# A change to a kernel

A Trainium2 kernel in Tile. Each change is traced through the code before it is run; then its result is given, and at the end why.

## The inputs

From the reference program:

~~~python
kernel_name = 'mk_conv_attn_hybrid_d2_conv_nhwc256_ae8ea6'
~~~

The reference program's inputs, by name, type and shape:

~~~text
x: float32 [4, 32, 96, 256]
L0_conv_t_in_w: float32 [1024, 256]
L0_conv_t_conv_w: float32 [512, 4]
L0_conv_t_conv_b: float32 [512]
L0_conv_t_xproj_w: float32 [48, 512]
L0_conv_t_dt_w: float32 [512, 16]
L0_conv_t_dt_b: float32 [512]
L0_conv_t_A_log: float32 [512, 16]
L0_conv_t_D: float32 [512]
L0_conv_t_out_w: float32 [256, 512]
L0_conv_d_in_w: float32 [1024, 256]
L0_conv_d_conv_w: float32 [512, 4]
L0_conv_d_conv_b: float32 [512]
L0_conv_d_xproj_w: float32 [48, 512]
L0_conv_d_dt_w: float32 [512, 16]
L0_conv_d_dt_b: float32 [512]
L0_conv_d_A_log: float32 [512, 16]
L0_conv_d_D: float32 [512]
L0_conv_d_out_w: float32 [256, 512]
L1_attn_Wt: float32 [256, 32]
L1_attn_Wx: float32 [256, 32]
L1_attn_bh: float32 [32]
L1_attn_Wa: float32 [32, 1]
L1_attn_ba: float32 [1]
L1_ffn_W_gat: float32 [256, 16]
L1_ffn_att_src: float32 [4, 4]
L1_ffn_att_dst: float32 [4, 4]
L1_ffn_b_gat: float32 [16]
L1_ffn_ln_gamma: float32 [16]
L1_ffn_ln_beta: float32 [16]
L1_ffn_W1: float32 [4, 256, 512]
L1_ffn_b1: float32 [4, 512]
L1_ffn_W2: float32 [4, 512, 256]
L1_ffn_b2: float32 [4, 256]
L1_ffn_edge_index: int32 [2, 1048576]
~~~

## The kernel

This version passes the check below. Parts that the changes do not touch are left out, as marked.

~~~python
from contextlib import ExitStack
from itertools import chain
import concourse.bass as bass
import concourse.tile as tile
from concourse import bass_isa, mybir
from concourse._compat import with_exitstack
F32 = mybir.dt.float32
I32 = mybir.dt.int32
U16 = mybir.dt.uint16
BF16 = mybir.dt.bfloat16
AF = mybir.ActivationFunctionType
ALU = mybir.AluOpType
AX = mybir.AxisListType
PSUM = bass.MemoryType.PSUM
P = 128
B, NV, S, C = 4, 32, 96, 256
TOK = NV * S
M = B * TOK
NT = TOK // P
KC = C // P
DI, DS, DR, DCONV = 512, 16, 16, 4
EC = DI // P
GN_G = 32
T = 384
# ... lines 25 to 31 stand in the diff
NQT = P // QU
KQ = TOK // NQT
# ... lines 34 to 40 stand in the diff
HF = HEADS * NEXP
NE = 1048576
EW = NE // P
E1, G1 = 128, 16
EU, EG = 32, 2
NH = M // P
VALID = 1 << 14
ROW = HEADS + HF
class Layer0:
    def __init__(self, ctx, tc, ident, a, x1):
        self.nc = nc = tc.nc
# ... lines 52 to 63 stand in the diff
        nc, wk, ps, const = self.nc, self.wk, self.ps, self.const
        gavg = const.tile([P, P], F32, tag="gavg", name="gavg")
        nc.sync.dma_start(gavg, self.a["gavg"])
        eps = const.tile([P, 1], F32, tag="eps", name="eps")
        nc.vector.memset(eps, 1e-5)
        self.gm = const.tile([P, KC, B], F32, tag="gm", name="gm")
        self.gr = const.tile([P, KC, B], F32, tag="gr", name="gr")
        HB = TOK // 2
        NB = HB // 512
        for b in range(B):
            gm = self.gm[:, :, b]
            mv = wk.tile([P, KC, 2], F32, tag="gmv", name="gmv")
            gv = wk.tile([P, KC], F32, tag="gv", name="gv")
# ... lines 77 to 83 stand in the diff
                nc.vector.bn_aggr(mv[:, k, :], stats.rearrange("p i n s -> p (i n s)"))
            pg = ps.tile([P, T], F32, tag="pp", name="pg")
            nc.tensor.matmul(pg[:, :KC], gavg, mv[:, :, 0], start=True, stop=True)
            nc.vector.tensor_copy(gm, pg[:, :KC])
            nc.vector.tensor_tensor(gv, mv[:, :, 0], gm, ALU.subtract)
            nc.vector.tensor_tensor(gv, gv, gv, ALU.mult)
            nc.vector.tensor_tensor(gv, gv, mv[:, :, 1], ALU.add)
            pg2 = ps.tile([P, T], F32, tag="pp", name="pg2")
# ... lines 92 to 289 stand in the diff
        self.ident, self.x1, self.x2, self.xn2T = ident, x1, x2, xn2T
        self.tab_s, self.tab_a = tab_s, tab_a
        pool = lambda name, bufs, **k: ctx.enter_context(tc.tile_pool(name=name, bufs=bufs, **k))
        const = self.const = pool("atc", 1)
        self.rows, self.th, self.wk = pool("atr", 2), pool("atb", TH_BUFS), pool("atw", 1)
        self.ps_e = pool("ate", PE_BUFS, space=PSUM)
        self.ps_v = pool("atv", PV_BUFS, space=PSUM)
        def load(name, shape, ap):
            t = const.tile(shape, F32, tag=name, name=name)
            nc.sync.dma_start(t, ap)
            return t
        self.wt = load("wt_rep", [P, KC, P], a["wt_rep"].rearrange("(k p) m -> p k m", p=P))
        self.wx = load("wx_rep", [P, KC, P], a["wx_rep"].rearrange("(k p) m -> p k m", p=P))
        self.bh = load("bh_rep", [P, 1], a["bh_rep"])
# ... lines 304 to 310 left out
        self.sel = const.tile([P, QU], F32, tag="sel", name="sel")
        nc.vector.tensor_tensor(self.sel, ident[:, :QU], ident[:, QU:2 * QU], ALU.add)
        for q in range(2, P // QU):
            nc.vector.tensor_tensor(self.sel, self.sel, ident[:, q * QU:(q + 1) * QU], ALU.add)
        self.state = [{} for _ in range(B)]
# ... lines 316 to 322 stand in the diff
    def inverse_roots(self, mv):
        rs = self.rows.tile([P, NT], F32, tag="lrs", name="lrs")
        self.nc.scalar.activation(rs, mv[:, :, 1], AF.Sqrt, bias=self.eps)
        self.nc.vector.reciprocal(rs, rs)
        return rs
    def normalized(self, to, of, mv, rs, n):
        self.nc.vector.tensor_scalar(to, of, mv[:, n, 0:1], rs[:, n:n + 1], ALU.subtract, ALU.mult)
    def statistics(self, mv, n, row):
        st = self.wk.tile([P, 6], F32, tag="lst", name="lst", bufs=2)
        self.nc.vector.bn_stats(st, row)
        self.nc.vector.bn_aggr(mv[:, n, :], st)
    def transposed(self, rows):
        t = self.wk.tile([P, KC, CT * P], F32, tag="xTc", name="xTc")
        pt = self.psum("pt")
        for k in range(KC):
            for i in range(CT):
                c0 = (k * CT + i) * P
                self.nc.tensor.transpose(pt[:, c0:c0 + P], rows[:, i, k * P:(k + 1) * P], self.ident)
        self.nc.vector.tensor_copy(t.rearrange("p k x -> p (k x)"), pt)
        return t
    def keys(self, b):
# ... lines 344 to 420 stand in the diff
        t, u = n // NU, n % NU
        if u == 0:
            s["mx"] = self.wk.tile([P, NU], F32, tag="mx", name="mx", bufs=3)
            s["pvs"] = self.wk.tile([P, NU, C + 1], F32, tag="pvs", name="pvs")
        mx, pvs = s["mx"], s["pvs"]
        nb = self.wk.tile([P, 1], F32, tag="nb", name="nb", bufs=2)
        pes = pe[:, :, :KQ // 2]
        nc.vector.tensor_reduce(mx[:, u:u + 1], pes, AX.XY, ALU.max)
        nc.vector.tensor_tensor(mx[:, u:u + 1], mx[:, u:u + 1], self.ba, ALU.add)
        nc.vector.tensor_tensor(nb, self.ba, mx[:, u:u + 1], ALU.subtract)
        pr = self.wk.tile([P, KQ], F32, tag="pr", name="pr")
        nc.scalar.activation(pr.rearrange("p (j x) -> p j x", j=2), pes, AF.Exp, bias=nb,
                             accum_out=pvs[:, u, C:])
        NK = KQ // P
        pT = self.wk.tile([P, NK, P], F32, tag="pT", name="pT")
        def turn(i0, i1):
            pt = self.psum("ptw")
            for i in range(i0, i1):
                nc.tensor.transpose(pt[:, (i - i0) * P:(i - i0 + 1) * P], pr[:, i * P:(i + 1) * P],
                                    self.ident)
            nc.vector.tensor_copy(pT[:, i0:i1, :].rearrange("p i x -> p (i x)"),
                                  pt[:, :(i1 - i0) * P])
        def values():
            pv = self.psum("pv")
            for i in range(NK):
# ... lines 446 to 455 stand in the diff
        NU = P // QU
        f = self.wk.tile([P, NU], F32, tag="f", name="f", bufs=2)
        x = self.wk.tile([P, C], F32, tag="x", name="x", bufs=2)
        row0 = b * TOK + t * P
        src = self.x1[b].rearrange("v s c -> (v s) c")[t * P:(t + 1) * P, :]
        def factors():
# ... lines 462 to 470 left out
        def factors2():
# ... lines 472 to 476 left out
        def together():
            sf = self.wk.tile([P, NU, QU], F32, tag="sf", name="sf")
            po = self.psum("po")
            for u in range(NU):
# ... lines 481 to 503 stand in the diff
                    nc.tensor.matmul(ph[:, i * HF:(i + 1) * HF], xT[:, k, i * P:(i + 1) * P],
                                     self.wg[:, k, :], start=(k == 0), stop=(k == KC - 1))
            hb = self.wk.tile([P, CT, ROW], F32, tag="hb", name="hb")
            db = self.wk.tile([P, CT, HEADS], F32, tag="db", name="db")
            nc.vector.tensor_copy(hb[:, :, HEADS:],
                                  ph[:, :CT * HF].rearrange("p (n f) -> p n f", f=HF))
            tmp = self.wk.tile([P, CT, HF], F32, tag="gtmp", name="gtmp")
            for rep, dst in ((self.asr, hb), (self.adr, db)):
                nc.vector.tensor_tensor(tmp, hb[:, :, HEADS:],
                                        rep.unsqueeze(1).to_broadcast([P, CT, HF]), ALU.mult)
                nc.vector.tensor_reduce(dst[:, :, 0:HEADS],
                                        tmp.rearrange("p n (h x) -> p n h x", x=NEXP),
# ... lines 516 to 553 stand in the diff
    move = p.tile([P, EW], U16, tag="move", name="move")
    count = p.tile([P, 1], F32, tag="count", name="count")
    nc.vector.tensor_scalar(bit, keep, -1.0, 1.0, ALU.mult, ALU.add)
    nc.vector.tensor_tensor_scan(move, bit, bit, 0.0, ALU.add, ALU.max)
# ... lines 558 to 568 left out
def steps_of(nc, p, count, name):
    most = p.tile([P, 1], F32, tag=f"m_{name}", name=f"m_{name}")
    steps = p.tile([P, 1], I32, tag=f"s_{name}", name=f"s_{name}")
# ... lines 572 to 574 left out
def graph_gates(tc, a, tab_s, tab_a, tab_d, gates):
    nc = tc.nc
    with ExitStack() as ctx:
        const = ctx.enter_context(tc.tile_pool(name="gc", bufs=1))
        def load(name, n):
            t = const.tile([P, n], F32, tag=name, name=name)
            nc.sync.dma_start(t, a[name])
            return t
# ... lines 583 to 604 left out
        acc = const.tile([P, NH, ROW], F32, tag="acc", name="acc")
# ... lines 606 to 629 left out
        with ExitStack() as ectx:
# ... lines 631 to 634 left out
            with tc.tile_pool(name="ge", bufs=2) as p:
# ... lines 636 to 647 left out
            with tc.tile_pool(name="g1", bufs=3) as p, \
                    tc.tile_pool(name="g1p", bufs=1, space=PSUM) as ps:
# ... lines 650 to 711 left out
        with tc.tile_pool(name="gf", bufs=1) as p:
# ... lines 713 to 767 left out
def experts(tc, a, x2, xn2T, gates, out):
    nc = tc.nc
    FC = FF // P
    TB = 512
    NQ = TB // P
    with ExitStack() as ctx:
        const = ctx.enter_context(tc.tile_pool(name="fc", bufs=1))
        io = ctx.enter_context(tc.tile_pool(name="fi", bufs=2))
        hp = ctx.enter_context(tc.tile_pool(name="fh", bufs=2))
        ps_h = ctx.enter_context(tc.tile_pool(name="fp", bufs=4, space=PSUM))
        ps_o = ctx.enter_context(tc.tile_pool(name="fo", bufs=4, space=PSUM))
# ... lines 779 to 794 left out
                h = hp.tile([P, FC, TB], F32, tag="h1", name="h1")
# ... lines 796 to 802 left out
                    po = ps_o.tile([P, TB], F32, tag="po", name="po3")
# ... lines 804 to 815 left out
    dram = ctx.enter_context(tc.tile_pool(name="dram", bufs=1, space=bass.MemoryType.DRAM))
    x1 = [dram.tile([NV, S, C], F32, tag=f"x1_{b}", name=f"x1_{b}") for b in range(B)]
    x2 = dram.tile([M, C], F32, tag="x2", name="x2")
# ... lines 819 to 823 left out
    ident = keep.tile([P, P], F32, tag="ident", name="ident")
# ... lines 825 to 884 left out
~~~

## The check

Each version is built for the chip and then run in the instruction-level simulator with its race detector on. The run must end, and the outputs must be finite and agree with the reference within bounds. A version can fail by a data race, a semaphore race, a deadlock, NaN or inf, wrong values, a read of memory that it has not written, or a refusal by the build. The simulator fills memory that was never written with NaN and refuses most reads of bytes that still belong to an earlier tile. Tile gives a tile its slot at its first write; tiles of one tag take their slots in the order in which the code first writes them, while other ready work may be reordered; a deadlock over slots is found when the kernel is built.

## Change 1, to the kernel above

~~~diff
--- before.py
+++ after.py
@@ -25,7 +25,7 @@
 NF = DR + 2 * DS
 SG = 4
 SB = 2
-PP_BUFS, PY_BUFS, DA_BUFS = 1, 1, 3
+DA_BUFS = 3
 U_ATT = 32
 R_ATT = P // U_ATT
 QU = 32
@@ -34,7 +34,6 @@
 LAG = 2
 CT = 2
 TH_BUFS, PE_BUFS, PV_BUFS = 3, 1, 1
-SPREAD = 0.95
 JB = 512
 NJ = TOK // JB
 HEADS, NEXP, FF = 4, 4, 512
@@ -52,12 +51,12 @@
         self.ident, self.a, self.x1 = ident, a, x1
         pool = lambda name, bufs, **k: ctx.enter_context(tc.tile_pool(name=name, bufs=bufs, **k))
         self.const, self.wk, self.st = pool("l0c", 1), pool("l0w", 1), pool("l0s", 2)
-        self.ps, self.ps_y = pool("l0p", PP_BUFS, space=PSUM), pool("l0y", PY_BUFS, space=PSUM)
+        self.ps, self.ps_u = pool("l0p", 1, space=PSUM), pool("l0u", 1, space=PSUM)
         self.dram = pool("l0d", 1, space=bass.MemoryType.DRAM)
         ps_a = pool("l0a", 1, space=PSUM)
         self.dA = [ps_a.tile([P, 512], F32, tag=f"dA{i}", name=f"dA{i}") for i in range(DA_BUFS)]
         self.turn = 0
-        self.xt = [self.dram.tile([KC, P, NV, S], F32, tag="xt", name="xt", bufs=2)
+        self.xt = [self.dram.tile([KC, P, NV, S], F32, tag="xt", name="xt", bufs=3)
                    for _ in range(B)]
         self.group_norm()
     def group_norm(self):
@@ -77,7 +76,7 @@
             for k in range(KC):
                 stats = wk.tile([P, 2, NB, 6], F32, tag="gst", name="gst")
                 for i in range(2):
-                    xs = self.st.tile([P, HB], F32, tag="h", name="xs")
+                    xs = wk.tile([P, HB], F32, tag="dt", name="xs", bufs=2)
                     nc.sync.dma_start(xs, self.a["xT"][k * P:(k + 1) * P, b, i * HB:(i + 1) * HB])
                     for j in range(NB):
                         nc.vector.bn_stats(stats[:, i, j, :], xs[:, j * 512:(j + 1) * 512])
@@ -92,198 +91,366 @@
             nc.tensor.matmul(pg2[:, :KC], gavg, gv, start=True, stop=True)
             nc.scalar.activation(self.gr[:, :, b], pg2[:, :KC], AF.Sqrt, bias=eps)
         nc.vector.reciprocal(self.gr, self.gr)
-    def weights(self, w, name, keys, bufs=1):
-        nc, t = self.nc, {}
-        def load(key, shape, ap, bufs=bufs):
-            if key in keys:
-                t[key] = self.const.tile(shape, F32, tag=f"w_{key}", name=f"{name}_{key}", bufs=bufs)
-                nc.sync.dma_start(t[key], ap)
+    def weights(self, way, keys, bufs=1):
+        nc, t, w = self.nc, {}, self.a[way]
         w_in = w["in_wT"].rearrange("(k p) e -> p k e", p=P)
-        load("in_x", [P, KC, DI], w_in[:, :, :DI])
-        load("in_z", [P, KC, DI], w_in[:, :, DI:])
-        load("conv", [P, EC, DCONV], w["conv_w"].rearrange("(c p) k -> p c k", p=P))
-        load("convb", [P, EC], w["conv_b"])
-        load("xproj", [P, EC, NF], w["xproj_wT"].rearrange("(c p) f -> p c f", p=P))
-        load("dt", [DR, DI], w["dt_wT"])
-        load("dtb", [P, EC], w["dt_b"])
-        load("A", [P, EC, DS], w["A_log"].rearrange("(c p) s -> p c s", p=P))
-        load("D", [P, EC], w["D"])
-        load("out", [P, EC, C], w["out_wT"].rearrange("(c p) d -> p c d", p=P))
-        if "A" in keys:
-            nc.scalar.activation(t["A"], t["A"], AF.Exp)
-            nc.vector.tensor_scalar(t["A"], t["A"], -1.0, None, ALU.mult)
-        for key in ("xproj", "D", "out"):
-            if key in keys:
-                nc.vector.tensor_scalar(t[key], t[key], 0.5, None, ALU.mult)
-        if "xproj" in keys:
-            b = t["xproj"][:, :, DR:DR + DS]
-            nc.vector.tensor_scalar(b, b, 0.5, None, ALU.mult)
+        aps = {
+            "in_x": ([P, KC, DI], w_in[:, :, :DI]),
+            "in_z": ([P, KC, DI], w_in[:, :, DI:]),
+            "conv": ([P, EC, DCONV], w["conv_w"].rearrange("(c p) k -> p c k", p=P)),
+            "convb": ([P, EC], w["conv_b"]),
+            "xproj": ([P, EC, NF], w["xproj_wT"].rearrange("(c p) f -> p c f", p=P)),
+            "dt": ([DR, DI], w["dt_wT"]),
+            "dtb": ([P, EC], w["dt_b"]),
+            "A": ([P, EC, DS], w["A_log"].rearrange("(c p) s -> p c s", p=P)),
+            "D": ([P, EC], w["D"]),
+            "out": ([P, EC, C], w["out_wT"].rearrange("(c p) d -> p c d", p=P)),
+        }
+        for key in keys:
+            shape, ap = aps[key]
+            t[key] = self.const.tile(shape, F32, tag=f"w_{key}", name=f"{way}_{key}", bufs=bufs)
+            nc.sync.dma_start(t[key], ap)
         return t
-    def front(self, b, way, i, blk):
+    def scale_front(self, t):
+        nc, x = self.nc, t["xproj"]
+        nc.vector.tensor_scalar(x, x, 0.5, None, ALU.mult)
+        nc.vector.tensor_scalar(x[:, :, DR:DR + DS], x[:, :, DR:DR + DS], 0.5, None, ALU.mult)
+    def scale_states(self, t):
+        nc = self.nc
+        nc.scalar.activation(t["A"], t["A"], AF.Exp)
+        nc.vector.tensor_scalar(t["A"], t["A"], -1.0, None, ALU.mult)
+        nc.vector.tensor_scalar(t["D"], t["D"], 0.5, None, ALU.mult)
+    def front(self, blk):
         nc, wk, ps = self.nc, self.wk, self.ps
-        L, ns = (S, T // NV) if way == "t" else (NV, T // NV)
-        blk.update(b=b, way=way, i=i, L=L)
-        if i == 0:
-            self.wf = self.weights(self.a[way], way, ("in_x", "conv", "convb", "xproj", "dt", "dtb"))
-        w = self.wf
-        xin = wk.tile([P, KC, T], F32, tag="xin", name="xin", bufs=2)
+        b, way, i, L = blk["b"], blk["way"], blk["i"], blk["L"]
+        ns = T // NV
+        jobs = {}
+        def at(slot):
+            return lambda f: jobs.setdefault(slot, []).append(f)
+        v = {}
+        @at(0 if way == "t" else 9)
+        def _():
+            v["xin"] = xin = wk.tile([P, KC, T], F32, tag="xin", name="xin", bufs=2)
+            for k in range(KC):
+                if way == "t":
+                    nc.sync.dma_start(xin[:, k, :],
+                                      self.a["xT"][k * P:(k + 1) * P, b, i * T:(i + 1) * T])
+                else:
+                    nc.sync.dma_start(xin[:, k, :].rearrange("p (v s) -> p v s", s=ns),
+                                      self.xt[b][k, :, :, i * ns:(i + 1) * ns])
+            if way == "t":
+                blk["x"] = lambda k: xin[:, k, :]
+            else:
+                blk["x"] = lambda k: xin[:, k, :].rearrange("p (v s) -> p s v", s=ns)
+            blk["xc"] = [None] * EC
         if way == "t":
-            for k in range(KC):
-                nc.sync.dma_start(xin[:, k, :],
-                                  self.a["xT"][k * P:(k + 1) * P, b, i * T:(i + 1) * T])
-                nc.vector.tensor_scalar(xin[:, k, :], xin[:, k, :], self.gm[:, k, b:b + 1],
-                                        self.gr[:, k, b:b + 1], ALU.subtract, ALU.mult)
-            x = blk["x"] = lambda k: xin[:, k, :]
-        else:
-            for k in range(KC):
-                nc.sync.dma_start(xin[:, k, :].rearrange("p (v s) -> p v s", s=ns),
-                                  self.xt[b][k, :, :, i * ns:(i + 1) * ns])
-            x = blk["x"] = lambda k: xin[:, k, :].rearrange("p (v s) -> p s v", s=ns)
-        yield
-        dt = wk.tile([P, EC, T], F32, tag="dt", name="dt", bufs=2)
-        blk["dt"], blk["xc"] = dt, []
-        for e in range(EC):
-            px = ps.tile([P, T], F32, tag="pp", name="px")
-            for k in range(KC):
-                nc.tensor.matmul(px, w["in_x"][:, k, e * P:(e + 1) * P], x(k),
-                                 start=(k == 0), stop=(k == KC - 1))
-            acc = wk.tile([P, T], F32, tag="acc", name="acc", bufs=2)
-            nc.vector.tensor_scalar(acc, px, w["conv"][:, e, DCONV - 1:DCONV],
-                                    w["convb"][:, e:e + 1], ALU.mult, ALU.add)
-            a3 = acc.rearrange("p (q l) -> p q l", l=L)
-            p3 = px.rearrange("p (q l) -> p q l", l=L)
-            for j in range(1, DCONV):
+            @at(8)
+            def _():
+                for k in range(KC):
+                    nc.vector.tensor_scalar(v["xin"][:, k, :], v["xin"][:, k, :],
+                                            self.gm[:, k, b:b + 1], self.gr[:, k, b:b + 1],
+                                            ALU.subtract, ALU.mult)
+        def conv(e, s_mm, s_c0, s_c1, s_th, s_out):
+            @at(s_mm)
+            def _():
+                v["px"] = ps.tile([P, T], F32, tag="pp", name="px")
+                for k in range(KC):
+                    nc.tensor.matmul(v["px"], self.wf["in_x"][:, k, e * P:(e + 1) * P],
+                                     blk["x"](k), start=(k == 0), stop=(k == KC - 1))
+            def tap(j):
+                a3 = v["acc"].rearrange("p (q l) -> p q l", l=L)
+                p3 = v["px"].rearrange("p (q l) -> p q l", l=L)
                 nc.vector.scalar_tensor_tensor(
-                    a3[:, :, j:], p3[:, :, :L - j], w["conv"][:, e, DCONV - 1 - j:DCONV - j],
+                    a3[:, :, j:], p3[:, :, :L - j], self.wf["conv"][:, e, DCONV - 1 - j:DCONV - j],
                     a3[:, :, j:], ALU.mult, ALU.add)
-            yield
-            xc = wk.tile([P, T], F32, tag="xc", name="xc", bufs=2 * EC - 1)
-            nc.scalar.activation(xc, acc, AF.Tanh, scale=0.5)
-            nc.vector.scalar_tensor_tensor(xc, xc, 1.0, acc, ALU.add, ALU.mult)
-            blk["xc"].append(xc)
-            yield
-        pd = ps.tile([P, T], F32, tag="pp", name="pd")
-        for e in range(EC):
-            nc.tensor.matmul(pd[:NF, :], w["xproj"][:, e, :], blk["xc"][e],
-                             start=(e == 0), stop=(e == EC - 1))
-        dbl = wk.tile([NF, T], F32, tag="dbl", name="dbl", bufs=1)
-        nc.vector.tensor_copy(dbl, pd[:NF, :])
-        blk["bc"] = self.dram.tile([2 * DS, T], F32, tag="bc", name="bc", bufs=3)
-        nc.sync.dma_start(blk["bc"], dbl[DR:, :])
-        yield
-        for e in range(EC):
-            pt = ps.tile([P, T], F32, tag="pp", name="pt")
-            nc.tensor.matmul(pt, w["dt"][:, e * P:(e + 1) * P], dbl[:DR, :], start=True, stop=True)
-            nc.vector.tensor_scalar(dt[:, e, :], pt, w["dtb"][:, e:e + 1], None, ALU.add)
-            yield
-        ua = self.st.tile([P, EC, T], F32, tag="h", name="ua")
-        ub = self.st.tile([P, EC, T], F32, tag="h", name="ub")
-        nc.vector.scalar_tensor_tensor(ua, dt, -1.0, dt, ALU.mult, ALU.min)
-        nc.scalar.activation(ua, ua, AF.Exp)
-        nc.gpsimd.tensor_scalar(ub, ua, 1.0, None, ALU.add)
-        nc.vector.scalar_tensor_tensor(ua, ub, 1.0, ua, ALU.subtract, ALU.subtract)
-        nc.scalar.activation(ub, ub, AF.Ln)
-        nc.gpsimd.tensor_tensor(ub, ub, ua, ALU.subtract)
-        nc.vector.scalar_tensor_tensor(dt, dt, 0.0, ub, ALU.max, ALU.add)
-        yield
-    def back(self, blk, step):
+            @at(s_c0)
+            def _():
+                v["acc"] = wk.tile([P, T], F32, tag="acc", name="acc", bufs=2)
+                nc.vector.tensor_scalar(v["acc"], v["px"], self.wf["conv"][:, e, DCONV - 1:DCONV],
+                                        self.wf["convb"][:, e:e + 1], ALU.mult, ALU.add)
+                tap(1)
+            @at(s_c1)
+            def _():
+                tap(2)
+                tap(3)
+                v["acc", e] = v["acc"]
+            @at(s_th)
+            def _():
+                xc = blk["xc"][e] = wk.tile([P, T], F32, tag="xc", name="xc", bufs=EC + 1)
+                nc.scalar.activation(xc, v["acc", e], AF.Tanh, scale=0.5)
+            @at(s_out)
+            def _():
+                xc = blk["xc"][e]
+                nc.vector.scalar_tensor_tensor(xc, xc, 1.0, v["acc", e], ALU.add, ALU.mult)
+        conv(0, 13, 14, 15, 16, 18)
+        conv(1, 19, 20, 21, 22, 24)
+        conv(2, 22, 23, 24, 25, 27)
+        conv(3, 25, 26, 27, 29, 30)
+        @at(31)
+        def _():
+            v["pd"] = ps.tile([P, T], F32, tag="pp", name="pd")
+            for e in range(EC):
+                nc.tensor.matmul(v["pd"][:NF, :], self.wf["xproj"][:, e, :], blk["xc"][e],
+                                 start=(e == 0), stop=(e == EC - 1))
+        @at(32)
+        def _():
+            v["dbl"] = wk.tile([NF, T], F32, tag="acc", name="dbl", bufs=2)
+            nc.vector.tensor_copy(v["dbl"], v["pd"][:NF, :])
+            blk["bc"] = self.dram.tile([2 * DS, T], F32, tag="bc", name="bc", bufs=3)
+            nc.sync.dma_start(blk["bc"], v["dbl"][DR:, :])
+            blk["dt"] = wk.tile([P, EC, T], F32, tag="dt", name="dt", bufs=2)
+            v["ua"] = wk.tile([P, EC, T], F32, tag="ua", name="ua")
+            v["ub"] = wk.tile([P, EC, T], F32, tag="ub", name="ub")
+        def step(e, s_mm, s_out):
+            @at(s_mm)
+            def _():
+                v["pt"] = ps.tile([P, T], F32, tag="pp", name="pt")
+                nc.tensor.matmul(v["pt"], self.wf["dt"][:, e * P:(e + 1) * P], v["dbl"][:DR, :],
+                                 start=True, stop=True)
+            @at(s_out)
+            def _():
+                bias = self.wf["dtb"][:, e:e + 1]
+                nc.vector.tensor_scalar(blk["dt"][:, e, :], v["pt"], bias, None, ALU.add)
+        step(0, 33, 33)
+        step(1, 34, 35)
+        step(2, 36, 36)
+        step(3, 37, 37)
+        @at(38)
+        def _():
+            nc.gpsimd.tensor_scalar(v["ua"], blk["dt"], 0.0, 2.0, ALU.max, ALU.mult)
+            nc.gpsimd.tensor_tensor(v["ua"], blk["dt"], v["ua"], ALU.subtract)
+        @at(40)
+        def _():
+            nc.scalar.activation(v["ua"], v["ua"], AF.Exp)
+        @at(41)
+        def _():
+            nc.gpsimd.tensor_scalar(v["ub"], v["ua"], 1.0, None, ALU.add)
+        @at(42)
+        def _():
+            nc.vector.scalar_tensor_tensor(v["ua"], v["ub"], 1.0, v["ua"], ALU.subtract,
+                                           ALU.subtract)
+        @at(44)
+        def _():
+            nc.scalar.activation(v["ub"], v["ub"], AF.Ln)
+        @at(45)
+        def _():
+            nc.gpsimd.tensor_tensor(v["ub"], v["ub"], v["ua"], ALU.subtract)
+        @at(47)
+        def _():
+            nc.vector.scalar_tensor_tensor(blk["dt"], blk["dt"], 0.0, v["ub"], ALU.max, ALU.add)
+        return jobs
+    def broadcast(self, blk, name, i):
+        t = self.st.tile([P, SB, T], F32, tag=name, name=name)
+        o = i * SB % DS + (DS if name == "bC" else 0)
+        self.nc.sync.dma_start(
+            t, blk["bc"][o:o + SB, :].unsqueeze(0).to_broadcast([P, SB, T]))
+        blk.setdefault(name, {})[i] = t
+    def back(self, blk, then):
         nc, wk, st, ps = self.nc, self.wk, self.st, self.ps
         L = blk["L"]
-        if blk["i"] == 0:
-            for t in self.dA:
-                nc.vector.memset(t[:, :T].rearrange("p (q l) -> p q l", l=L)[:, :, 0:1], 0.0)
-            self.wb = self.weights(self.a[blk["way"]], blk["way"], ("in_z", "A", "D", "out"))
-        w, x, dt = self.wb, blk["x"], blk["dt"]
-        out = blk["out"] = []
+        jobs, later = {}, {}
+        NG = DS // SG
+        HALF = SG // SB
+        y = blk["y"] = [None] * EC
+        z = {}
+        def put(slot, f):
+            where, slot = (jobs, slot) if slot < 48 else (later, slot - 48)
+            where.setdefault(slot, []).append(f)
+        def fetch(name, j):
+            n = EC * NG * HALF
+            if j < n or then:
+                self.broadcast(blk if j < n else then, name, j % n)
         def inner(t):
             return t.rearrange("p (q l) -> p q l", l=L)[:, :, 1:]
+        def decays(e, i):
+            def f():
+                for s in range(2):
+                    dA = self.dA[self.turn % DA_BUFS]
+                    self.turn += 1
+                    z["dA", e, i + s] = dA
+                    nc.scalar.activation(inner(dA[:, :T]), inner(blk["dt"][:, e, :]), AF.Exp,
+                                         scale=blk["w"]["A"][:, e, i + s:i + s + 1])
+            return f
+        def inputs(e, j):
+            def f():
+                dB = z["dB"] = st.tile([P, SB, T], F32, tag="dB", name="dB", bufs=1)
+                nc.vector.tensor_tensor(dB, blk["bB"].pop(j),
+                                        z["dtu"].unsqueeze(1).to_broadcast([P, SB, T]), ALU.mult)
+                fetch("bB", j + 2)
+            return f
+        def scans(e, i, j):
+            def f():
+                h = z["h", j] = st.tile([P, SB, T], F32, tag="h", name="h", bufs=3)
+                for s in range(SB):
+                    nc.vector.tensor_tensor_scan(h[:, s, :], z.pop(("dA", e, i + s))[:, :T],
+                                                 z["dB"][:, s, :], 0.0, ALU.mult, ALU.add)
+            return f
+        def outputs(j):
+            def f():
+                h = z["h", j]
+                nc.gpsimd.tensor_tensor(h, h, blk["bC"].pop(j), ALU.mult)
+                fetch("bC", j + 2)
+            return f
+        def sums(e, j):
+            def f():
+                h0, h1 = z.pop(("h", j)), z.pop(("h", j + 1))
+                nc.gpsimd.tensor_tensor(h0, h0, h1, ALU.add)
+                nc.gpsimd.tensor_tensor(h0[:, 0, :], h0[:, 0, :], h0[:, 1, :], ALU.add)
+                nc.gpsimd.tensor_tensor(y[e], y[e], h0[:, 0, :], ALU.add)
+            return f
+        def begin(e):
+            def f():
+                z["dtu"] = self.ps_u.tile([P, T], F32, tag="dtu", name="dtu")
+                nc.vector.tensor_tensor(z["dtu"], blk["dt"][:, e, :], blk["xc"][e], ALU.mult)
+            return f
+        def skip(e):
+            def f():
+                y[e] = wk.tile([P, T], F32, tag="y", name="y", bufs=EC + 1)
+                nc.gpsimd.tensor_scalar(y[e], blk["xc"][e], blk["w"]["D"][:, e:e + 1], None,
+                                        ALU.mult)
+            return f
+        def gate(e):
+            def f():
+                nc.gpsimd.tensor_tensor(y[e], y[e], z["zs", e], ALU.mult)
+            return f
+        def gate_product(e):
+            def f():
+                z["pz"] = ps.tile([P, T], F32, tag="pp", name="pz")
+                for k in range(KC):
+                    nc.tensor.matmul(z["pz"], blk["w"]["in_z"][:, k, e * P:(e + 1) * P],
+                                     blk["x"](k), start=(k == 0), stop=(k == KC - 1))
+            return f
+        def gate_tanh(e):
+            def f():
+                z["zs", e] = wk.tile([P, T], F32, tag="zs", name="zs")
+                nc.scalar.activation(z["zs", e], z["pz"], AF.Tanh, scale=0.5)
+            return f
+        def gate_out(e):
+            def f():
+                nc.vector.scalar_tensor_tensor(z["zs", e], z["zs", e], 1.0, z["pz"], ALU.add,
+                                               ALU.mult)
+            return f
         for e in range(EC):
-            py = self.ps_y.tile([P, T], F32, tag="py", name="py")
-            dtu = wk.tile([P, T], F32, tag="dtu", name="dtu", bufs=2)
-            nc.gpsimd.tensor_tensor(dtu, dt[:, e, :], blk["xc"][e], ALU.mult)
-            for g in range(DS // SG):
-                h = st.tile([P, SG, T], F32, tag="h", name="h")
-                for s0 in range(0, SG, SB):
-                    i0 = g * SG + s0
-                    bB = st.tile([P, SB, T], F32, tag="bB", name="bB")
-                    bC = st.tile([P, SB, T], F32, tag="bC", name="bC")
-                    for t, o in ((bB, 0), (bC, DS)):
-                        row = blk["bc"][o + i0:o + i0 + SB, :]
-                        nc.sync.dma_start(t, row.unsqueeze(0).to_broadcast([P, SB, T]))
-                    dB = st.tile([P, SB, T], F32, tag="dB", name="dB", bufs=1)
-                    nc.vector.tensor_tensor(dB, bB, dtu.unsqueeze(1).to_broadcast([P, SB, T]),
-                                            ALU.mult)
-                    for s in range(SB):
-                        dA = self.dA[self.turn % DA_BUFS]
-                        self.turn += 1
-                        nc.scalar.activation(inner(dA[:, :T]), inner(dt[:, e, :]), AF.Exp,
-                                             scale=w["A"][:, e, i0 + s:i0 + s + 1])
-                        nc.vector.tensor_tensor_scan(h[:, s0 + s, :], dA[:, :T], dB[:, s, :], 0.0,
-                                                     ALU.mult, ALU.add)
-                    hs = h[:, s0:s0 + SB, :]
-                    nc.gpsimd.tensor_tensor(hs, hs, bC, ALU.mult)
-                n = SG // 2
-                while n:
-                    nc.gpsimd.tensor_tensor(h[:, :n, :], h[:, :n, :], h[:, n:2 * n, :], ALU.add)
-                    n //= 2
-                nc.tensor.matmul(py, self.ident, h[:, 0, :], start=(g == 0),
-                                 stop=(g == DS // SG - 1))
-                step()
-                yield
-            pz = ps.tile([P, T], F32, tag="pp", name="pz")
-            for k in range(KC):
-                nc.tensor.matmul(pz, w["in_z"][:, k, e * P:(e + 1) * P], x(k),
-                                 start=(k == 0), stop=(k == KC - 1))
-            zs = wk.tile([P, T], F32, tag="zs", name="zs", bufs=2)
-            nc.scalar.activation(zs, pz, AF.Tanh, scale=0.5)
-            nc.vector.scalar_tensor_tensor(zs, zs, 1.0, pz, ALU.add, ALU.mult)
-            yv = wk.tile([P, T], F32, tag="yv", name="yv", bufs=EC)
-            nc.vector.scalar_tensor_tensor(yv, blk["xc"][e], w["D"][:, e:e + 1], py,
-                                           ALU.mult, ALU.add)
-            nc.gpsimd.tensor_tensor(yv, yv, zs, ALU.mult)
-            out.append(yv)
+            for g in range(NG):
+                m = e * NG + g
+                s, j, i = 3 * m, HALF * m, g * SG
+                if g == 0:
+                    put(s, begin(e))
+                put(s, inputs(e, j))
+                put(s, decays(e, i))
+                put(s + 1, scans(e, i, j))
+                put(s + 1, inputs(e, j + 1))
+                put(s + 1, decays(e, i + SB))
+                put(s + 2, scans(e, i + SB, j + 1))
+                put(s + 2, outputs(j))
+                put(s + 3, outputs(j + 1))
+                put(s + 3, sums(e, j))
+            put(12 * e + 1, skip(e))
+            put(12 * e + 4, gate_product(e))
+            put(12 * e + 5, gate_tanh(e))
+            put(12 * e + 6, gate_out(e))
+            put(12 * e + 12, gate(e))
+        return jobs, later
     def end(self, blk):
-        nc, wk, ps, w = self.nc, self.wk, self.ps, self.wb
-        b, i, yv = blk["b"], blk["i"], blk["out"]
+        nc, wk, ps = self.nc, self.wk, self.ps
+        b, i, y = blk["b"], blk["i"], blk["y"]
         ns, nv, nq = T // NV, T // S, P // NV
-        if blk["way"] == "t":
-            for k in range(KC):
-                po = ps.tile([P, T], F32, tag="pp", name="po")
-                for e in range(EC):
-                    nc.tensor.matmul(po, w["out"][:, e, k * P:(k + 1) * P], yv[e],
-                                     start=(e == 0), stop=(e == EC - 1))
-                xo = wk.tile([P, T], F32, tag="xo", name="xo", bufs=1)
-                nc.vector.tensor_copy(xo, po)
-                nc.sync.dma_start(self.xt[b][k, :, i * nv:(i + 1) * nv, :],
-                                  xo.rearrange("p (v s) -> p v s", s=S))
-            return
-        for q in range(T // P):
-            s0 = i * ns + q * nq
-            xr = wk.tile([P, C], F32, tag="xr", name="xr", bufs=2)
-            nc.sync.dma_start(xr, self.a["x"][b, :, s0:s0 + nq, :].rearrange("v s c -> s v c"))
-            po = ps.tile([P, T], F32, tag="pp", name="po2")
-            for e in range(EC):
-                nc.tensor.matmul(po[:, :C], yv[e][:, q * P:(q + 1) * P], w["out"][:, e, :],
-                                 start=(e == 0), stop=(e == EC - 1))
-            nc.vector.tensor_tensor(xr, xr, po[:, :C], ALU.add)
-            nc.sync.dma_start(self.x1[b][:, s0:s0 + nq, :].rearrange("v s c -> s v c"), xr)
+        jobs, v = {}, {}
+        def first(k):
+            def f():
+                po = v["po"] = ps.tile([P, T], F32, tag="pp", name="po")
+                w = blk["wo"]["out"]
+                if blk["way"] == "t":
+                    for e in range(EC):
+                        nc.tensor.matmul(po, w[:, e, k * P:(k + 1) * P], y[e],
+                                         start=(e == 0), stop=(e == EC - 1))
+                else:
+                    s0 = i * ns + k * nq
+                    v["xr"] = wk.tile([P, C], F32, tag="xo", name="xr")
+                    nc.sync.dma_start(v["xr"],
+                                      self.a["x"][b, :, s0:s0 + nq, :].rearrange("v s c -> s v c"))
+                    for e in range(EC):
+                        nc.tensor.matmul(po[:, :C], y[e][:, k * P:(k + 1) * P], w[:, e, :],
+                                         start=(e == 0), stop=(e == EC - 1))
+            return f
+        def second(k):
+            def f():
+                if blk["way"] == "t":
+                    xo = wk.tile([P, T], F32, tag="xo", name="xo")
+                    nc.vector.tensor_copy(xo, v["po"])
+                    nc.sync.dma_start(self.xt[b][k, :, i * nv:(i + 1) * nv, :],
+                                      xo.rearrange("p (v s) -> p v s", s=S))
+                else:
+                    s0 = i * ns + k * nq
+                    nc.vector.tensor_tensor(v["xr"], v["xr"], v["po"][:, :C], ALU.add)
+                    nc.sync.dma_start(self.x1[b][:, s0:s0 + nq, :].rearrange("v s c -> s v c"),
+                                      v["xr"])
+            return f
+        for k, (s0, s1) in zip(range(KC if blk["way"] == "t" else T // P),
+                               ((2, 3), (7, 8), (9, 11))):
+            jobs[s0], jobs[s1] = [first(k)], [second(k)]
+        return jobs
     def run(self):
-        order = [(b, way, i) for b in range(B) for way in "td" for i in range(TOK // T)]
-        ahead = None
-        for n, key in enumerate(order):
-            if ahead is None:
-                blk = {}
-                ahead = self.front(*key, blk)
-            for _ in ahead:
-                yield key[0], False, 3.0
-            now, ahead = blk, None
-            if n + 1 < len(order) and (key[1], order[n + 1][1]) != ("t", "d"):
-                blk = {}
-                ahead = self.front(*order[n + 1], blk)
-            for _ in self.back(now, lambda: next(ahead, None) if ahead is not None else None):
-                yield key[0], False, 10.0
-            self.end(now)
-            yield key[0], key[1:] == ("d", TOK // T - 1), 3.0
+        order, NBLK = [], TOK // T
+        for b in range(B):
+            order += [(b, "t", i) for i in range(1 if b else 0, NBLK)]
+            if b + 1 < B:
+                order.append((b + 1, "t", 0))
+            order += [(b, "d", i) for i in range(NBLK)]
+        blocks = [{"b": b, "way": w, "i": i, "L": S if w == "t" else NV} for b, w, i in order]
+        FRONT, STATES = ("in_x", "conv", "convb", "xproj", "dt", "dtb"), ("A", "D", "in_z")
+        def states_weights(blk):
+            blk["w"] = {**self.weights(blk["way"], ("A", "D"), 2), **self.weights(blk["way"], ("in_z",))}
+            self.scale_states(blk["w"])
+        first = blocks[0]
+        self.wf = self.weights(first["way"], FRONT)
+        self.scale_front(self.wf)
+        states_weights(first)
+        for slot, fs in sorted(self.front(first).items()):
+            for f in fs:
+                f()
+            yield None
+        left, ending = {}, {}
+        for n, blk in enumerate(blocks):
+            then = blocks[n + 1] if n + 1 < len(blocks) else None
+            old = blocks[n - 1] if n else None
+            fresh = then and n + 2 < len(blocks) and blocks[n + 2]["way"] != then["way"]
+            if old is None or old["way"] != blk["way"]:
+                for t in self.dA:
+                    self.nc.vector.memset(
+                        t[:, :T].rearrange("p (q l) -> p q l", l=blk["L"])[:, :, 0:1], 0.0)
+            if old is None:
+                for j in range(2):
+                    for name in ("bB", "bC"):
+                        self.broadcast(blk, name, j)
+            jobs, later = self.back(blk, then)
+            ahead = self.front(then) if then else {}
+            for slot in range(48):
+                fs = left.get(slot, []) + jobs.get(slot, []) + ending.get(slot, []) + ahead.get(slot, [])
+                for f in fs:
+                    f()
+                if slot == 12:
+                    if old is None or old["way"] != blk["way"]:
+                        blk["wo"] = self.weights(blk["way"], ("out",))
+                        w = blk["wo"]["out"]
+                        self.nc.vector.tensor_scalar(w, w, 0.5, None, ALU.mult)
+                    else:
+                        blk["wo"] = old["wo"]
+                if slot == 42 and then:
+                    if then["way"] == blk["way"]:
+                        then["w"] = blk["w"]
+                    else:
+                        states_weights(then)
+                    if fresh:
+                        self.wf = self.weights(blocks[n + 2]["way"], FRONT)
+                        self.scale_front(self.wf)
+                yield (old["b"] if old and slot == 11 and (old["way"], old["i"]) == ("d", NBLK - 1)
+                       else None)
+            left, ending = later, self.end(blk)
+        for slot in range(12):
+            for f in left.get(slot, []) + ending.get(slot, []):
+                f()
+            yield blocks[-1]["b"] if slot == 11 else None
 class Attention:
     def __init__(self, ctx, tc, ident, a, x1, x2, xn2T, tab_s, tab_a):
         self.nc = nc = tc.nc
@@ -316,7 +483,7 @@
     def psum(self, name):
         return self.ps_v.tile([P, JB], F32, tag="pv", name=name)
     def tiles_of(self, x, j):
-        t = self.wk.tile([P, CT, C], F32, tag="x4", name="x4")
+        t = self.wk.tile([P, CT, C], F32, tag="x4", name="x4", bufs=2)
         self.nc.sync.dma_start(
             t, x[j * CT * P:(j + 1) * CT * P, :].rearrange("(n p) c -> p n c", p=P))
         return t
@@ -344,77 +511,104 @@
         nc, s = self.nc, self.state[b]
         x1 = self.x1[b].rearrange("v s c -> (v s) c")
         mv = s["mv"] = self.rows.tile([P, NT, 2], F32, tag="mv1", name="mv1")
-        for j in range(NT // CT):
-            x = self.tiles_of(x1, j)
+        N = NT // CT
+        x = self.tiles_of(x1, 0)
+        for j in range(N):
+            ahead = self.tiles_of(x1, (j + 1) % N)
             for i in range(CT):
                 self.statistics(mv, j * CT + i, x[:, i, :])
-            yield 1.0
+            x = ahead
+            yield
         rs = s["rs"] = self.inverse_roots(mv)
-        krep = s["krep"] = self.rows.tile([P, TOK], F32, tag="krep", name="krep")
-        qsel = s["qsel"] = self.rows.tile([P, TOK // R_ATT], F32, tag="qsel", name="qsel")
+        krep = self.rows.tile([P, TOK], F32, tag="krep", name="krep")
+        qsel = self.rows.tile([P, TOK // R_ATT], F32, tag="qsel", name="qsel")
         W = CT * P
-        for j in range(NT // CT):
-            x = self.tiles_of(x1, j)
+        for j in range(N):
+            ahead = self.tiles_of(x1, j + 1) if j + 1 < N else None
             for i in range(CT):
                 self.normalized(x[:, i, :], x[:, i, :], mv, rs, j * CT + i)
+            yield
             xT = self.transposed(x)
-            yield 2.0
+            x = ahead
+            yield
             pq = self.psum("pq")
-            for k in range(KC):
-                nc.tensor.matmul(pq[:, :W], self.wt[:, k, :], xT[:, k, :], start=(k == 0),
-                                 stop=(k == KC - 1))
+            for c0, w in ((0, self.wt), (W, self.wx)):
+                for k in range(KC):
+                    nc.tensor.matmul(pq[:, c0:c0 + W], w[:, k, :], xT[:, k, :], start=(k == 0),
+                                     stop=(k == KC - 1))
             for r in range(R_ATT):
                 rp = slice(r * U_ATT, (r + 1) * U_ATT)
                 nc.vector.tensor_copy(
                     qsel[rp, j * W // R_ATT:(j + 1) * W // R_ATT],
                     pq[rp, :W].rearrange("p (g r) -> p g r", r=R_ATT)[:, :, r])
-            yield 2.0
-            pk = self.psum("pk")
-            for k in range(KC):
-                nc.tensor.matmul(pk[:, :W], self.wx[:, k, :], xT[:, k, :], start=(k == 0),
-                                 stop=(k == KC - 1))
-            nc.vector.tensor_scalar(krep[:, j * W:(j + 1) * W], pk[:, :W], self.bh, None, ALU.add)
-            yield 2.0
-    def values_of(self, b):
+            nc.vector.tensor_scalar(krep[:, j * W:(j + 1) * W], pq[:, W:2 * W], self.bh, None,
+                                    ALU.add)
+            if j == N - 1:
+                s["krep"], s["qsel"] = krep, qsel
+            yield
+    def load_values(self, b):
         s = self.state[b]
         xn = s["xn"] = self.rows.tile([P, NT, C], F32, tag="xn", name="xn", bufs=1)
         src = self.x1[b].rearrange("v s c -> (v s) c").rearrange("(n p) c -> p n c", p=P)
         for q in range(NJ):
             self.nc.sync.dma_start(xn[:, q * 4:(q + 1) * 4, :], src[:, q * 4:(q + 1) * 4, :])
-        for n in range(NT):
-            self.normalized(xn[:, n, :], xn[:, n, :], s["mv"], s["rs"], n)
         s["mv2"] = self.rows.tile([P, NT, 2], F32, tag="mv2", name="mv2")
-    def units(self, b):
-        nc, s = self.nc, self.state[b]
+    def normalize_values(self, b, q):
+        s = self.state[b]
+        for n in range(q * NT // 6, (q + 1) * NT // 6):
+            self.normalized(s["xn"][:, n, :], s["xn"][:, n, :], s["mv"], s["rs"], n)
+    def units(self, side):
+        nc = self.nc
         todo, behind = [], []
         NK = QU // R_ATT
+        PER = TOK // R_ATT
         def scores(pe, k, th):
             for j in range(2):
                 for q in range(NQT):
                     c0 = q * KQ + j * KQ // 2
                     nc.tensor.matmul(pe[q * QU:(q + 1) * QU, j, :KQ // 2], self.wa[:, k, :],
                                      th[:, c0:c0 + KQ // 2], start=(k == 0), stop=(k == NK - 1))
-        for i in range(TOK // R_ATT + LAG):
-            if i < TOK // R_ATT:
+        def beside():
+            while side:
+                try:
+                    return next(side[0])
+                except StopIteration:
+                    side.pop(0)
+        i = 0
+        while i < B * PER + LAG or todo:
+            b, col = divmod(i, PER)
+            if b < B and "krep" not in self.state[b]:
+                yield "wait"
+                beside()
+                continue
+            if b < B:
+                s = self.state[b]
                 th = self.th.tile([P, TOK], F32, tag="th", name="th")
-                nc.scalar.activation(th, s["krep"], AF.Tanh, bias=s["qsel"][:, i:i + 1])
+                nc.scalar.activation(th, s["krep"], AF.Tanh, bias=s["qsel"][:, col:col + 1])
                 behind.append(th)
-            if i == LAG:
-                self.values_of(b)
-            if i >= LAG:
+            yield b
+            busy = None
+            if behind and i >= LAG:
                 n, k = divmod(i - LAG, NK)
                 if k == 0:
                     pe = self.ps_e.tile([P, 2, JB], F32, tag="pe", name="pe")
                 scores(pe, k, behind.pop(0))
                 if k == NK - 1:
                     assert not todo
-                    todo = self.unit_tail(b, n, pe)
-                elif todo:
-                    todo.pop(0)()
-            yield
-        for f in todo:
-            f()
-            yield
+                    todo = self.unit_tail(*divmod(n, TOK // QU), pe)
+                    busy = True
+            if todo and busy is None:
+                busy = todo.pop(0)()
+            if b < B and col == LAG + 3:
+                self.load_values(b)
+            if b < B and LAG + 4 <= col < LAG + 10:
+                self.normalize_values(b, col - LAG - 4)
+            if b and col == LAG + 10:
+                side.append(self.after(b - 1))
+            if busy is None:
+                beside()
+            i += 1
+        side.append(self.after(B - 1))
     def unit_tail(self, b, n, pe):
         nc, s = self.nc, self.state[b]
         NU = P // QU
@@ -446,10 +640,14 @@
                 for q in range(NQT):
                     nc.tensor.matmul(pv[q * QU:(q + 1) * QU, :C], pT[:, i, q * QU:(q + 1) * QU],
                                      s["xn"][:, q * NK + i, :], start=(i == 0), stop=(i == NK - 1))
-            nc.vector.tensor_copy(pvs[:, u, :C], pv[:, :C])
-        steps = [lambda: turn(0, 4), lambda: turn(4, NK), values]
+            s["pv"] = pv
+            return "pv"
+        def kept():
+            nc.vector.tensor_copy(pvs[:, u, :C], s["pv"][:, :C])
+        steps = [lambda: turn(0, 4), lambda: turn(4, NK), values, kept]
         if u == NU - 1:
-            steps += self.tile_tail(b, t, mx, pvs)
+            first, *rest = self.tile_tail(b, t, mx, pvs)
+            steps = steps[:3] + [lambda: (kept(), first())[1]] + rest
         return steps
     def tile_tail(self, b, t, mx, pvs):
         nc, s = self.nc, self.state[b]
@@ -481,23 +679,33 @@
                 nc.vector.tensor_scalar(sf[:, u, :], self.sel, f[:, u:u + 1], None, ALU.mult)
                 nc.tensor.matmul(po[u * QU:(u + 1) * QU, :C + 1], sf[:, u, :], pvs[:, u, :],
                                  start=True, stop=True)
+            s["po"] = po
+            return "po"
+        def outputs():
+            po = s["po"]
             sm = self.wk.tile([P, 1], F32, tag="sm", name="sm", bufs=2)
             nc.vector.reciprocal(sm, po[:, C:C + 1])
             nc.vector.scalar_tensor_tensor(x, po[:, :C], sm, x, ALU.mult, ALU.add)
             self.statistics(s["mv2"], t, x)
             nc.sync.dma_start(self.x2[row0:row0 + P, :], x)
-        return [factors, factors2, together]
+        return [factors, factors2, together, outputs]
     def after(self, b):
         nc, mv = self.nc, self.state[b]["mv2"]
+        N = NT // CT
+        x2 = self.x2[b * TOK:(b + 1) * TOK, :]
+        x = self.tiles_of(x2, 0)
         rs = self.inverse_roots(mv)
-        for j in range(NT // CT):
+        yield
+        for j in range(N):
             rowsd = slice(b * TOK + j * CT * P, b * TOK + (j + 1) * CT * P)
-            x = self.tiles_of(self.x2[b * TOK:(b + 1) * TOK, :], j)
+            ahead = self.tiles_of(x2, j + 1) if j + 1 < N else None
             for i in range(CT):
                 self.normalized(x[:, i, :], x[:, i, :], mv, rs, j * CT + i)
+            yield
             xT = self.transposed(x)
             nc.sync.dma_start(self.xn2T[:, :, rowsd].rearrange("k p m -> p k m"), xT)
-            yield 2.0
+            x = ahead
+            yield
             ph = self.psum("ph")
             for i in range(CT):
                 for k in range(KC):
@@ -516,38 +724,25 @@
                                         AX.X, ALU.add)
             nc.sync.dma_start(self.tab_s[rowsd, :].rearrange("(n p) f -> p n f", p=P), hb)
             nc.sync.dma_start(self.tab_a[rowsd, :].rearrange("(n p) f -> p n f", p=P), db)
-            yield 2.0
+            yield
 def layers(tc, ident, a, x1, x2, xn2T, tab_s, tab_a):
+    E = mybir.EngineType
     with ExitStack() as ctx:
         l0 = Layer0(ctx, tc, ident, a, x1)
         att = Attention(ctx, tc, ident, a, x1, x2, xn2T, tab_s, tab_a)
-        flow = l0.run()
-        def first_layer(b):
-            for _, done, worth in flow:
-                yield worth
-                if done:
-                    return
-        for part in (first_layer(0), att.keys(0)):
-            for _ in part:
-                pass
-        STEPS = TOK // R_ATT
-        for b in range(B):
-            beside, worth = [], 0.0
-            if b > 0:
-                beside.append(att.after(b - 1))
-                worth += 4.0 * NT / CT
-            if b + 1 < B:
-                beside += [first_layer(b + 1), att.keys(b + 1)]
-                worth += TOK // T * 2 * (4 * EC * 10.0 + 3.0) + 14 * 3.0 + 7.0 * NT / CT
-            beside, due = chain(*beside), 0.0
-            for _ in att.units(b):
-                due += worth / (SPREAD * STEPS)
-                while due > 0:
-                    due -= next(beside, worth)
-            for _ in beside:
-                pass
-        for _ in att.after(B - 1):
-            pass
+        flow, side = l0.run(), []
+        with tc.manual_schedule(engines={E.PE, E.Activation, E.DVE, E.Pool}):
+            def slot():
+                done = next(flow, None)
+                if done is not None:
+                    side.append(att.keys(done))
+            while not side:
+                slot()
+            for now in att.units(side):
+                slot()
+            for part in side:
+                for _ in part:
+                    pass
 def packed_edges(nc, p, keep, values):
     go = p.tile([P, EW], U16, tag="go", name="go")
     bit = p.tile([P, EW], U16, tag="bit", name="bit")
~~~

### Trace

1. The diff, in order.
- Constants: PP_BUFS, PY_BUFS and SPREAD go; DA_BUFS stays 3.
- PSUM pools: `l0y` becomes `l0u`. DRAM `xt` gets `bufs=3`.
- `group_norm`: `xs` moves to tag "dt" in `wk`.
- `weights`: reshaped, with scaling split out.
- `front`, `back`, `end`: return jobs keyed by slot. Tags: xin, pp, acc, xc, dt, ua, ub, dtu, dB, h, bB, bC, y, zs, xo, and bc in DRAM.
- `run`: new block order, with two blocks in flight.
- Attention: `x4` gets `bufs=2`; `keys`, `units` and `after` are re-paced; pv is read one step later.
- `layers`: uses `manual_schedule` for PE, Activation, DVE and Pool.

2. PSUM space. pp 1 + dtu 1 + dA 3 + `pe` of [P,2,512] 2 + `pv` 1 = 8 banks, which is exactly the eight that the Trainium skill gives for PSUM. `dtu` is written by VectorE from SBUF and is the only PSUM input in `inputs`. Every `nc.gpsimd` operand (y, xc, D, zs, h, bC, dt, ua, ub) is in SBUF. This closes.

3. With the engines in program order, can pp with one buffer block? Gate products are written at slots 4, 16, 28, 40 and last read at 6, 18, 30, 42. Convolutions occupy 13-15, 19-21, 22-24, 25-27. pd is 31-32, and the steps are 33, 34-35, 36, 37. The endings are 2-3, 7-8, 9-11. No interval overlaps another, so each reader precedes the next first write.

4. Other rings.
- acc (2): made at 14, 20, 23, 26, last read at 18, 24, 27, 30. The third takes the first's slot and the fourth the second's. `dbl` at 32 takes the third's, free since 27.
- xc (5): new ones at 16, 22, 25, 29. The current ones finish at 1, 13, 25, 37. At 25, `skip(2)` is in `jobs`, which precedes `ahead`. At 29 four are live and the fifth is free.
- y (5): the next y[0] comes at slot 1 while four old ones live. Old y is last read at 7 or 9, and y[1] is made at 13.
- h (3): made at 3m+1 and 3m+2, summed at 3m+3; the next is at 3m+4.
- dB (1): `scans` is put before the following `inputs` in slot s+1.

All close.

5. dA: three tiles, two written per half group. Slot s writes two. Slot s+1 scans them before `decays` writes two more. The key `("dA", e, i + s)` keeps the right tile. Column zero is reset when the way changes, after slot 47, when no scan is left. `later` holds only outputs, sums and the gate. Correct.

6. Broadcast rows. `fetch` at j=30 asks for `then`'s row 0. `inputs(3, 30)` runs at slot 45, and `then["bc"]` is made at 32. `outputs(31)` runs in the next block's slot 0 and fetches bC row 1, which is wanted at slot 3. Two tiles of each live at once. Closed by `blk["bc"] = self.dram.tile(` at slot 32.

7. Weights. For a new way, in_z is reloaded at 42, after its last use at 40. A and D have two buffers, since decays run to 46. `out` is reloaded at 12, after the last ending product at 9. `self.wf` is reloaded at 42, after its last use at 37. These close.

8. Softplus: `ua = dt - 2*max(dt,0)` is -|dt|, the same value as the old `min(-dt, dt)`. The halvings of xproj, D and out are all kept. Closed.

9. Attention. A last unit has turn, turn, values, kept with factors, factors2, together, outputs: seven steps over k = 0..6, so `assert not todo` holds at k = 7. After `values` and `together` the return is non-None, so `beside()` cannot take the single pv slot before `kept` or `outputs`. `x4` holds the current and the next tile, and only `side[0]` runs. Closed as far as the printed lines show.

10. Does each `d` block read a complete `xt`? The old code refused to run a front ahead when the pair was `("t", "d")`. The new code always does `ahead = self.front(then) if then else {}`. A t block's output is written by `second(k)` in `ending`, that is in slots 3 and 8 of the following block. The d front reads `self.xt[b][k, :, :, i * ns:(i + 1) * ns]` at slot 9 of the block before its own. So there must be one block between the last t block and d 0.

11. First trip, b=0. NBLK = 3072/384 = 8. The order is (0,t,0..7), (1,t,0), (0,d,0..7). During (1,t,0), `old` is (0,t,7): its endings write views 28-31 at slots 3 and 8, and the front of (0,d,0) reads at slot 9. Sound. Batches 1 and 2 have the same spacer: (2,t,0) and (3,t,0).

12. Last trip, b=3. `if b + 1 < B:` is 4 < 4, false, so no spacer is appended. The order ends (3,t,1..7), (3,d,0..7). During n = (3,t,7), `then` is (3,d,0). At slot 9 the front issues the DMA over all 32 views of `xt[3]`, columns 0..11. `ending` in that block is that of (3,t,6), which writes views 24-27. Views 28-31 come from (3,t,7), whose y is still being computed at slot 9; its `end` runs one block later.

13. Could something delay that read? Tile derives dependencies from accesses in traced order, so a write traced later becomes a write after read and waits for the read. It cannot order the read behind it. `manual_schedule` covers PE, Activation, DVE and Pool. Even a DMA left to the scheduler keeps the write-after-read edge. The read therefore precedes its data on every schedule.

14. What lies in views 28-31 then? `xt` has tag "xt" with `bufs=3` and four tiles, so xt[3] takes the slot that an earlier batch's tile, xt[0], released. Its views 0-27 have been written by (3,t,0..6). The bytes of views 28-31 have not been written under xt[3] and still hold the earlier tile's data. By the check's statement most reads of bytes that still belong to an earlier tile are refused. Were the bytes accepted, finite old data would give wrong values.

15. Weighing. Slot rings, banks and weights close. The certain fault is the missing spacer for the last batch: (3,d,0) loads views 28-31 of xt[3] before (3,t,7) writes them. It is no race, because the later write is ordered after the read. The forecast is a read of bytes still belonging to another tile, with wrong values as the lesser alternative if DRAM reuse were not policed.

Verdict before the run: it reads memory that it has not written, or goes out of bounds (chance of passing: 4 in 100).

### Result

The version produced NaN or inf.

~~~text
NonfiniteError: xt_97 has 6144 nan elements, 12.5%
~~~

## Trying a fix

Step 12 found this fault. The message fits it: one load of `xt` into `xin` covers 128 x 32 x 12 = 49152 elements, and views 28-31 are 128 x 4 x 12 = 6144 of them, which is 12.5%. A repair must supply a block between (3,t,7) and (3,d,0).

~~~diff
--- before.py
+++ after.py
@@ -395,6 +395,5 @@
         for b in range(B):
             order += [(b, "t", i) for i in range(1 if b else 0, NBLK)]
-            if b + 1 < B:
-                order.append((b + 1, "t", 0))
+            order.append((min(b + 1, B - 1), "t", 0))
             order += [(b, "d", i) for i in range(NBLK)]
         blocks = [{"b": b, "way": w, "i": i, "L": S if w == "t" else NV} for b, w, i in order]
~~~

The last batch now has a spacer, a repeated (3,t,0). In it (3,t,7) writes views 28-31 at slots 3 and 8, before the front of (3,d,0) reads at slot 9. The repeat rewrites views 0-3 with equal values; its writes wait for that read, and later d fronts wait for them. Rings and weight reloads see the same pattern as in earlier batches. The cost is one repeated block; a second fault in attention could still have been hidden. Chance of passing: 82 in 100.

The patched version passed the check.

The run confirms that a block in that place cures the fault; the patched version was not run on a chip. The tries' "must supply a block" is too strong: what has to come first is the stores of views 28-31, and running the endings before the front would also do. The patch keeps the overlap and the block order, but computes and stores (3,t,0) twice. The pass does not prove attention's order apart from these inputs.

## Why change 1 failed

The rule comes from the code: a `d` front needs every view of its batch's `xt`, and a t block's views are stored one block after it is computed, so the last stores have to be traced before the load. Before the change, `self.end(now)` stored each block before the `back` of the next one began. A front could start earlier, during that block's own `back`, but the test on `("t", "d")` held the first `d` front until after `self.end(now)`.

A chip would be harmed (not run): by the code the load precedes the store, so batch 3 would compute on whatever those bytes hold.

The trace in hindsight. Steps 10 and 12 decided it: the store one block late, and no spacer for the last batch.

Step 14 is false for this run in "still hold the earlier tile's data": the simulator found NaN elements, so it treated the bytes as unwritten. Its claim that `xt[3]` takes a slot released by `xt[0]` was a guess about the allocator, and the NaN elements do not bear it out. Step 15's "bytes still belonging to another tile" repeats the error.

The result agrees with step 13: NaN was read and no race was reported. Step 9 rests partly on the left-out bodies of `factors` and `factors2`; the patched version passed with them unchanged.

To carry over. When a change software-pipelines blocks, compare the slot where a block's output is stored with the slot where its consumer loads it, and walk the block order through the last batch, where a conditional spacer may be missing.
